# A change to a kernel

A Trainium2 kernel in raw Bass. Each change is traced through the code before it is run; then its result is given, and at the end why.

## The inputs

From the reference program:

~~~python
kernel_name = 'mk_adj_resnorm_d2_adj_r2_625ab3'
~~~

The reference program's inputs, by name, type and shape:

~~~text
x: float32 [8, 1024, 256]
adj: float32 [8, 1024, 1024]
L0_gnn_W1: float32 [512, 256]
L0_gnn_b1: float32 [512]
L0_gnn_gamma: float32 [512]
L0_gnn_beta: float32 [512]
L0_gnn_W2: float32 [256, 512]
L0_gnn_b2: float32 [256]
L1_gnn_W: float32 [256, 512]
~~~

## The kernel

This version passes the check below. Parts that the changes do not touch are left out, as marked.

~~~python
from contextlib import ExitStack
import concourse.bass as bass
from concourse import mybir
F32 = mybir.dt.float32
F32R = mybir.dt.float32r
BF16 = mybir.dt.bfloat16
ALU = mybir.AluOpType
ACT = mybir.ActivationFunctionType
P = 128
NORM_EPS = 1e-5
DEG_EPS = 1e-6
TINY = 1.1754944e-38
# ... lines 13 to 21 stand in the diff
    "VM": (5, 1, 3, 5, 1, 3, 5, 1),
    "L": (2, 3, 4, 5, 0, 1, 2, 3),
}
SPLIT = 4096.0
# ... lines 26 to 39 stand in the diff
    DH = W1.shape[0]
    NT = C // P
    ND = D // P
    NH = DH // P
    CH = 512
    NCH = C // CH
    assert NCH == 2 and NT == 8 and ND == 2 and NH == 4
    Q = 32
    NB = P // Q
    RB = C // NB
# ... lines 50 to 55 stand in the diff
    def add_set(name, part):
        tb = TRANSPOSE_BANKS[0 if name == "bW2" else len(set_of) % 2]
        set_of[name, part] = tb, sum(other == tb for other, _ in set_of.values())
# ... lines 59 to 72 left out
    turn = [0]
    def add_job(stage, tile):
        if stage in PRODUCT_BANKS:
            bank = PRODUCT_BANKS[stage][tile]
        else:
            bank = TRANSPOSE_BANKS[turn[0] % 2]
            turn[0] += 1
        bank_of[stage, tile] = bank
        nth[stage, tile] = fills[bank]
        fills[bank] += 1
    for e in range(NT):
# ... lines 84 to 98 stand in the diff
    for i in range(NT + 1):
        if i < NT:
            add_job("TX", i)
# ... lines 102 to 107 left out
    with ctx:
        at = [(nc.sbuf_base + 63) // 64 * 64]
        def place(name, shape, dt, offset=None):
            n = 4 if dt != BF16 else 2
            for d in shape[1:]:
                n *= d
            if offset is None:
                offset = at[0]
                at[0] += (n + 63) // 64 * 64
            return nc.alloc_sbuf_tensor_at(name, shape, dt, offset=offset), offset, offset + (n + 63) // 64 * 64
        raw, raw_at, _ = place("raw", [P, NT, C], F32)
        H, H_at, _ = place("H", [P, NT, C], F32R)
        adjT, _, _ = place("adjT", [P, NT, C], F32)
        HT, HT_at, _ = place("HT", [P, NT, C], F32R)
        x_hi, _, _ = place("x_hi", [P, NT, DP], F32R)
        x_lo, x_lo_at, _ = place("x_lo", [P, NT, D], F32R)
        m_hi, m_hi_at, _ = place("m_hi", [P, NT, D], F32R)
        m_lo, m_lo_at, _ = place("m_lo", [P, NT, D], F32R)
        x_in, _, _ = place("x_in", [P, NT, D], F32)
        xres, xres_at, _ = place("xres", [P, NT, D], F32)
        w_row, _, _ = place("w_row", [P, C], F32)
# ... lines 129 to 152 stand in the diff
        assert nxt <= x_lo_at + 4 * NT * D
        WL_cross = [x_hi[:, 2 * d:2 * d + 2, 0:D] for d in range(ND)]
        x1_high = [x_hi[:, 2 * ND + n, 0:D] for n in range(X1_SLOTS)]
        x1_low, _, nxt = place("x1_low", [P, X1_SLOTS, D], F32R, H_at + 4 * C * X1_IN_H)
        x1_cross, _, nxt = place("x1_cross", [P, X1_SLOTS, D], F32R, nxt)
        assert nxt <= H_at + 4 * C * NT and 2 * ND + X1_SLOTS <= NT
        W1n, _, nxt = place("W1n", [P, NH, D], F32, m_hi_at)
        W2n, _, nxt = place("W2n", [P, ND, DH], F32, nxt)
# ... lines 161 to 173 stand in the diff
        assert NT >= 2 * NH and at[0] <= nc.sbuf_usable_end, (at[0], nc.sbuf_usable_end)
        psum = ctx.enter_context(nc.psum_tensor("bank", [P, N_BANKS, 512], F32))
        banks = [psum[:, n, :] for n in range(N_BANKS)]
        def sem(name):
            return ctx.enter_context(nc.semaphore(name))
        bank_full = [sem(f"bank_full{n}") for n in range(N_BANKS)]
        bank_empty = [sem(f"bank_empty{n}") for n in range(N_BANKS)]
        raw_loaded = [sem(f"raw_loaded{n}") for n in range(NT // 2)]
        adjB_loaded = [sem(f"adjB_loaded{n}") for n in range(NT)]
        first_rows_loaded = [sem(f"first_rows_loaded{n}") for n in range(NT)]
        first_x_loaded = [sem(f"first_x_loaded{n}") for n in range(NT // 2)]
        adjT_ready, first_x_hi = (sem(n) for n in ("adjT_ready", "first_x_hi"))
        x_loaded, w_loaded, W2_loaded, W1_loaded, WL_loaded, gamma_loaded, beta_loaded, bias_loaded, table_loaded = (
# ... lines 187 to 192 stand in the diff
        q_hi_done, q_split, y_ones = (sem(n) for n in ("q_hi_done", "q_split", "y_ones"))
# ... lines 194 to 202 stand in the diff
            sem(n) for n in ("WL_high_done", "WL_scaled", "WL_low_done", "WL_cross_done"))
        x1_high_done, x1_scaled, x1_cross_done = (sem(n) for n in ("x1_high_done", "x1_scaled", "x1_cross_done"))
        shift_1_done, shift_o_done, mean_1_scaled, mean_o_scaled = (
            sem(n) for n in ("shift_1_done", "shift_o_done", "mean_1_scaled", "mean_o_scaled"))
        deg_done, rdeg_done, o_done, sum_done = (sem(n) for n in ("deg_done", "rdeg_done", "o_done", "sum_done"))
        norms = ("h", "1", "o")
        stats_done = sem("stats_done")
# ... lines 210 to 216 stand in the diff
            return banks[bank_of[stage, tile]]
        def full(stage, tile, b):
            n = bank_of[stage, tile]
            return bank_full[n], b * fills[n] + (setup_fills[n] + nth[stage, tile] + 1)
        def emptied(stage, tile, b):
            n = bank_of[stage, tile]
            return bank_empty[n], b * fills[n] + (setup_empties[n] + nth[stage, tile] + 1)
        def free(stage, tile, b):
            n = bank_of[stage, tile]
            return bank_empty[n], b * fills[n] + (setup_empties[n] + nth[stage, tile])
        def set_full(name, part):
            tb, turn = set_of[name, part]
            return bank_full[tb], turn + 1
        def set_empty(name, part):
            tb, turn = set_of[name, part]
            return bank_empty[tb], turn + 1
        def set_bank(name, part):
            return banks[set_of[name, part][0]]
        def fills_bank(ins, stage, tile):
            ins.then_inc(bank_full[bank_of[stage, tile]], 1)
        def empties_bank(ins, stage, tile):
            ins.then_inc(bank_empty[bank_of[stage, tile]], 1)
# ... lines 239 to 242 left out
        def store_run(queue, t, a):
            n = a * RB + t * Q
            queue.dma_start(out[B - 1, n:n + Q, :], xres[a * Q:(a + 1) * Q, t, :]).then_inc(out_stored, 16)
        block = ctx.enter_context(nc.Block())
        @block.sync
        def _(sp):
# ... lines 249 to 257 stand in the diff
                                     .rearrange("(t r) e -> r t e", r=Q)).then_inc(raw_loaded[j], 16)
            def load_first_rows(t):
                sp.dma_start(raw[:, t, :], adj[0, t * P:(t + 1) * P, :]).then_inc(first_rows_loaded[t], 16)
# ... lines 261 to 286 left out
            sp.dma_start(W1n[:, :, :], W1.rearrange("(t p) d -> p t d", p=P)).then_inc(W1_loaded, 16)
            load_first_rows(7)
# ... lines 289 to 299 stand in the diff
                    load_x(b + 1)
                    load_graph(b + 1)
                    for t in range(NT):
                        sp.wait_ge(H_ready, (b + 1) * NT + t + 1)
# ... lines 304 to 323 left out
            sp.wait_ge(out_stored, OUT_0 + OUT_B * (B - 2) + 16 * NB * (NT // 2 + 1))
        @block.gpsimd
        def _(pool):
            nc.gpsimd.memset(ident[:, :], 0.0).then_inc(ident_zero, 1)
# ... lines 328 to 333 stand in the diff
                                    base=0, pattern=[[-1, P]], channel_multiplier=1).then_inc(ident_ready, 1)
            def split_x(b):
                pool.wait_ge(x_hi_done, b)
# ... lines 337 to 346 stand in the diff
                add_b2(b)
            def add_b2(b):
# ... lines 349 to 352 left out
            def shift_of(norm, which, rstd, shift, scaled, done, i, b):
                pool.wait_ge(rstd_done[norm], b * NT + i + 1)
                nc.gpsimd.tensor_tensor(shift[:, i:i + 1], mv[:, which, i, 0:1], rstd[:, i:i + 1], ALU.mult)                  .then_inc(scaled, 1)
# ... lines 356 to 365 stand in the diff
                                            ALU.subtract).then_inc(q_split, 1)
                for d in range(ND):
# ... lines 368 to 395 left out
        @block.scalar
        def _(act):
# ... lines 398 to 403 stand in the diff
                act.wait_ge(x_loaded, b * IN_B)
                nc.scalar.activation(x_hi[:, :, 0:D], x_in[:, :, :], ACT.Copy).then_inc(x_hi_done, 1)
            def split_first_x_hi(j):
                act.wait_ge(first_x_loaded[j], 16)
                nc.scalar.activation(x_hi[:, 2 * j:2 * j + 2, 0:D], x_in[:, 2 * j:2 * j + 2, :], ACT.Copy)\
                  .then_inc(first_x_hi, 1)
            def take_weight(name, part, target):
                act.wait_ge(*set_full(name, part))
                nc.scalar.activation(target, set_bank(name, part)[:, :], ACT.Copy)\
                  .then_inc(bank_empty[set_of[name, part][0]], 1)
            def scale_W2(part):
# ... lines 415 to 423 stand in the diff
                act.wait_ge(rBe_ready, b * NT + (e + 1 if stage == "S1" else NT))
                nc.scalar.activation(m_hi[:, e, :], bank(stage, e)[:, 0:D], ACT.Identity, scale=rBe[:, e:e + 1])\
                  .then_inc(m_hi_done, 1)
            def root(norm, which, std, i, b):
                act.wait_ge(var_done[norm], b * NT + i + 1)
                nc.scalar.activation(std[:, i:i + 1], mv[:, which, i, 1:2], ACT.Sqrt, bias=eps_c)\
                  .then_inc(std_done[norm], 1)
# ... lines 431 to 435 left out
            def take_set(name, part):
                if name == "W1":
                    take_weight("W1", part, W1T[:, part, :])
                elif name == "WL":
                    take_weight("WL", part, WLT[:, part, :])
                elif name == "W2":
# ... lines 442 to 448 stand in the diff
                take_adjT(c, 0)
                if c in BETWEEN:
# ... lines 451 to 456 left out
                if c == NT - 2:
                    for d in range(ND):
                        act.wait_ge(*set_empty("W1", d))
                        nc.scalar.activation(W1_high[:, d, :], W1T[:, d, :], ACT.Copy, scale=ROUND_DOWN)\
                          .then_inc(W1_high_done, 1)
            for e in range(NT):
# ... lines 463 to 513 stand in the diff
                for d in range(ND):
                    nc.scalar.activation(WL_high[:, d, :], WLT[:, d, :], ACT.Copy, scale=ROUND_DOWN)\
                      .then_inc(WL_high_done, 1)
                for d in range(ND):
                    nc.scalar.activation(WL_cross[d], WLT[:, d, :].rearrange("p (a c) -> p a c", a=2), ACT.Copy,
                                         scale=ROUND_DOWN / SPLIT).then_inc(WL_scaled, 1)
                def centre_rows(norm, rstd, shift, done, i):
                    act.wait_ge(done, b * NT + i + 1)
                    nc.scalar.activation(xres[:, i, :], xres[:, i, :], ACT.Identity,
                                         scale=rstd[:, i:i + 1], bias=shift[:, i:i + 1]).then_inc(normed[norm], 1)
# ... lines 524 to 530 left out
                for i in range(NT):
                    root("1", 1, std_1, i, b)
                    if i > 0:
                        centre_rows("1", rstd_1, shift_1, shift_1_done, i - 1)
# ... lines 535 to 540 stand in the diff
                        centre_rows("1", rstd_1, shift_1, shift_1_done, NT - 1)
                    act.wait_ge(*full("V", i, b))
                    empties_bank(nc.scalar.activation(yv[:, i, 0:2 * D], bank("V", i)[:, :], ACT.Copy,
                                                      scale=1.0 + 1.0 / SPLIT), "V", i)
# ... lines 545 to 550 stand in the diff
                        for a in range(NB // 2, NB):
                            store_run(act, NT - 2, a)
                    root("o", 2, std_o, i, b)
# ... lines 554 to 566 left out
        def _(dve):
# ... lines 568 to 575 left out
            def sum_Dn(c, b, into, loaded):
# ... lines 577 to 581 left out
                nc.vector.scalar_tensor_tensor(out=into[:, :], in0=raw[:, c, :], scalar=0.0, in1=w_row[:, :],
                                               op0=ALU.not_equal, op1=ALU.mult,
                                               accum_out=dn[:, c:c + 1]).then_inc(dn_ready, 1)
            def build_rDn(b):
# ... lines 586 to 598 stand in the diff
            def centre(norm, which, rows, rstd, i, b):
                dve.wait_ge(rstd_done[norm], b * NT + i + 1)
                nc.vector.tensor_scalar(rows, rows, mv[:, which, i, 0:1], rstd[:, i:i + 1],
                                        ALU.subtract, ALU.mult).then_inc(normed[norm], 1)
            def moments(norm, which, src, i, b):
                nc.vector.bn_stats(stats[:, i, :], src)
                dve.drain()
                nc.vector.bn_aggr(mv[:, which, i, :], stats[:, i, :]).then_inc(var_done[norm], 1)
# ... lines 607 to 688 left out
            for e in range(N_SIDE, NT):
                take_rBe(e, 0)
                sum_Dn(4 + e - N_SIDE, 0, unread, (first_rows_loaded[4 + e - N_SIDE], 16))
                take_m_lo("S1", e, 0, e)
            for t in range(4 + NT - N_SIDE, NT):
# ... lines 694 to 761 stand in the diff
                    take_m_lo("S3", e, b, NT + e)
                next_Dn((NT - 1,), unread)
# ... lines 764 to 839 left out
        def _(pe):
            mm = nc.tensor.matmul
            pe.wait_ge(ident_ready, 1)
            def transpose_four(name, part, four):
                tb, turn = set_of[name, part]
                if turn > 0:
                    pe.wait_ge(bank_empty[tb], turn)
                for j, src in enumerate(four):
                    last = nc.tensor.transpose(banks[tb][:, j * P:(j + 1) * P], src, ident[:, :])
                last.then_inc(bank_full[tb], 1)
# ... lines 850 to 873 left out
            def s1_step(e, c, b):
# ... lines 875 to 877 left out
                for n, args in enumerate((hi, lo) if c < NT - 1 else (lo, hi)):
                    last = mm(*args, start=(c == 0 and n == 0), stop=(c == NT - 1 and n == 1))
# ... lines 880 to 883 left out
            def transpose_set(name, part):
# ... lines 885 to 891 left out
                elif name == "W2":
                    pe.wait_ge(W2_loaded, 16)
# ... lines 894 to 907 stand in the diff
                transpose_adj(c, 0)
# ... lines 909 to 922 left out
            for e in range(N_SIDE, NT):
                pe.wait_ge(*free("S1", e, 0))
                for c in range(NT):
# ... lines 926 to 932 stand in the diff
                        job = ch * ND + d
                        if k == 0:
                            pe.wait_ge(*free("S2", job, b))
                        for n, m in enumerate((m_hi, m_lo)):
                            last = mm(bank("S2", job)[:, :], m[:, k, d * P:(d + 1) * P],
                                      HT[:, k, ch * CH:(ch + 1) * CH], start=(k == 0 and n == 0),
                                      stop=(k == NT - 1 and n == 1))
                        if k == NT - 1:
                            fills_bank(last, "S2", job)
                for k in range(NT):
                    pe.wait_ge(HT_ready, b * NT + max(NT // NCH, k + 1))
# ... lines 944 to 993 stand in the diff
                    for d in range(ND):
                        last = nc.tensor.transpose(bank("TX", i)[:, d * P:(d + 1) * P],
# ... lines 996 to 1036 left out
def kernel(**inputs):
# ... lines 1038 to 1043 left out
    for name in _INS:
        a = _np.ascontiguousarray(inputs[name])
        arrays[f"in_{name}_dram"] = a
        args.append(nc.dram_tensor(f"in_{name}_dram", a.shape, _mybir.dt.from_np(a.dtype), kind="ExternalInput").ap())
    shape = inputs['x'].shape
    args.append(nc.dram_tensor("out_0_dram", shape, _mybir.dt.from_np(_np.dtype('float32')),
# ... lines 1050 to 1053 left out
~~~

## The check

Each version is built for the chip and then run in the instruction-level simulator with its race detector on. The run must end, and the outputs must be finite and agree with the reference within bounds. A version can fail by a data race, a semaphore race, a deadlock, NaN or inf, wrong values, a read of memory that it has not written, or a refusal by the build. The simulator fills memory that was never written with NaN and refuses most reads of bytes that still belong to an earlier tile.

## Change 1, to the kernel above

~~~diff
--- before.py
+++ after.py
@@ -13,9 +13,9 @@
 PRODUCT_BANKS = {
     "S1": (0, 1, 2, 3, 4, 5, 7, 6),
     "S2": (2, 3, 4, 5),
-    "P": (0, 1, 0, 1, 0, 1, 0, 1),
-    "M": (2, 3, 2, 3, 2, 3, 2, 3),
-    "Q": (4, 5, 4, 5, 4, 5, 4, 5),
+    "P": (0, 6, 2, 0, 6, 4, 2, 0),
+    "M": (1, 7, 3, 1, 7, 5, 3, 1),
+    "Q": (6, 7, 4, 5, 6, 7, 4, 5),
     "S3": (0, 1, 2, 3, 4, 5, 0, 1),
     "S4": (2, 3, 4, 5, 0, 1, 2, 3),
     "V": (4, 0, 2, 4, 0, 2, 4, 0),
@@ -26,14 +26,13 @@
 ROUND_DOWN = 1.0 - 0.5 / SPLIT
 TRANSPOSE_BANKS = (6, 7)
 N_BANKS = 8
-SECOND_CHUNK = {0: (0, 1, 2, 3), 1: (4, 5), 2: (6, 7)}
-LAG_T = 2
-LAG_Q = 3
-H_SLOTS = 3
+Q_FIRST = 5
+T_SLOTS = 3
 FIRST_DN_AT = (4, 6)
 X1_SLOTS = 3
 H_EARLY = 5
 X1_IN_H = 6
+DN_IN_Q = {5: (0,), 6: (1,)}
 DN_BEFORE = {4: (4,), 5: (5,), 7: (6,)}
 def graph_net(nc, x, adj, W1, b1, gamma, beta, W2, b2, WL, out):
     B, C, D = x.shape
@@ -50,6 +49,8 @@
     assert RB == Q * NT
     DP = D + 2
     YP = 2 * D + 1
+    NJ = NCH * NH
+    NSQ = NCH * (NH - 1)
     BETWEEN = {1: ("gamma",), NT - 3: ("W1", "W1"), NT - 2: ("W2", "W2"), NT - 1: ("WL", "WL")}
     N_SIDE = TRANSPOSE_BANKS[0]
     set_of = {}
@@ -84,15 +85,11 @@
         add_job("S1", e)
     for j in range(NCH * ND):
         add_job("S2", j)
-    for s in range(NT + LAG_Q):
-        if s < NT:
-            add_job("M", s)
-            add_job("P", s)
-        if 0 <= s - LAG_Q < NT - 1:
-            add_job("Q", s - LAG_Q)
-        if 0 <= s - LAG_T < NT:
-            add_job("TH", s - LAG_T)
-    add_job("Q", NT - 1)
+    for j in range(NJ):
+        add_job("P", j)
+        add_job("M", j)
+    for i in range(NT):
+        add_job("Q", i)
     for stage in ("S3", "S4"):
         for e in range(NT):
             add_job(stage, e)
@@ -129,24 +126,27 @@
         W1_high, _, _ = place("W1_high", [P, ND, DH], F32R)
         W1_low, _, _ = place("W1_low", [P, ND, DH], F32R)
         W1_cross, _, _ = place("W1_cross", [P, ND, DH], F32R)
-        gW2T, _, _ = place("gW2T", [P, NH, D], F32)
+        gW2T, _, _ = place("gW2T", [P, NH, D + 1], F32)
         WLT, _, _ = place("WLT", [P, ND, 2 * D], F32)
-        b1_row, _, _ = place("b1_row", [P, DH], F32)
+        ssum_0, _, _ = place("ssum_0", [P, CH], F32)
         b2_row, _, _ = place("b2_row", [P, D], F32)
         bW2_row, _, _ = place("bW2_row", [P, D], F32)
         q_f32, q_at, _ = place("q_f32", [P, 2, D], F32)
         ident, _, _ = place("ident", [P, P], F32)
         small, _, _ = place("small", [P, 24, NT], F32)
         z_high, _, nxt = place("z_high", [P, ND, C], F32R, raw_at)
+        z_f32, _, _ = place("z_f32", [P, ND, C], F32, nxt)
         z_low, _, nxt = place("z_low", [P, ND, C], F32R, nxt)
         z_cross, _, nxt = place("z_cross", [P, ND, C], F32R, nxt)
-        hrow, _, nxt = place("hrow", [P, H_SLOTS, DH], F32, nxt)
-        xnT, _, nxt = place("xnT", [P, NH, P], F32, nxt)
+        hpre, hpre_at, nxt = place("hpre", [P, T_SLOTS, CH], F32, nxt)
+        ssum_1, _, nxt = place("ssum_1", [P, CH], F32, nxt)
+        ssum = (ssum_0, ssum_1)
+        hT, _, _ = place("hT", [P, NH, C], F32, m_hi_at)
         assert nxt <= raw_at + 4 * NT * C
         adjB, _, _ = place("adjB", [P, NT, NB, RB], F32, raw_at)
         yv, _, nxt = place("yv", [P, NT, YP], F32, HT_at)
         o_f32, _, nxt = place("o_f32", [P, 2, D], F32, nxt)
-        unread_Q, _, _ = place("unread_Q", [P, C], BF16, m_lo_at + 4 * D * (NT - 2))
+        unread_Q, _, _ = place("unread_Q", [P, C], BF16, hpre_at + 4 * CH * (T_SLOTS - 1))
         unread, _, _ = place("unread", [P, C], BF16, q_at)
         WL_high, _, nxt = place("WL_high", [P, ND, 2 * D], F32R, x_lo_at)
         WL_low, _, nxt = place("WL_low", [P, ND, 2 * D], F32R, nxt)
@@ -161,13 +161,16 @@
         WLn, _, nxt = place("WLn", [P, ND, 2 * D], F32, nxt)
         beta_row, _, nxt = place("beta_row", [P, DH], F32, nxt)
         bW2_wide, _, nxt = place("bW2_wide", [P, ND, P], F32, nxt)
-        gamma_n, _, _ = place("gamma_n", [P, P], F32, nxt)
+        gamma_n, _, nxt = place("gamma_n", [P, P], F32, nxt)
+        mean_n, _, nxt = place("mean_n", [P, P], F32, nxt)
+        assert nxt <= m_lo_at + 4 * NT * D and m_lo_at == m_hi_at + 4 * NT * D
+        W2_mean = ssum_0[:, 0:D]
         W1T, _, _ = place("W1T", [P, ND, DH], F32, xres_at)
         def col(n):
             return small[:, n, :]
         (dn, dn_pos, dn_safe, dn_inv, rDn, be_safe, rBe, deg_safe, rdeg, std_h, rstd_h, std_1, rstd_1,
-         std_o, rstd_o, gb, rDn_main, rDn_cross, shift_h, shift_1, shift_o) = (col(n) for n in (*range(16), *range(18, 23)))
-        gamma_c, bW2_c, eps_c = gb[:, 0:NH], gb[:, NH:NH + ND], small[:, 16, 0:1]
+         std_o, rstd_o, gb, shift_1, shift_o) = (col(n) for n in (*range(16), 18, 19))
+        gamma_c, b1_c, bW2_c, eps_c = gb[:, 0:NH], gb[:, NH:2 * NH], small[:, 20, 0:ND], small[:, 16, 0:1]
         zero_c = small[:, 23, 0:1]
         stats, _, _ = place("stats", [P, NT, 6], F32)
         mv, _, _ = place("mv", [P, 3, NT, 2], F32)
@@ -187,6 +190,8 @@
             sem(n) for n in ("x_loaded", "w_loaded", "W2_loaded", "W1_loaded", "WL_loaded",
                               "gamma_loaded", "beta_loaded", "bias_loaded",
                               "table_loaded"))
+        row_stored, row_loaded = sem("row_stored"), sem("row_loaded")
+        rDn_dram = nc.dram_tensor("rDn_row", [C], F32)
         ident_zero, ident_ready, zero_ready, eps_ready, ones_ready, x_split, x_hi_done, xb_part, xb_ready = (
             sem(n) for n in ("ident_zero", "ident_ready", "zero_ready", "eps_ready", "ones_ready", "x_split", "x_hi_done",
                              "xb_part", "xb_ready"))
@@ -194,9 +199,12 @@
         H_ready, HT_ready, dn_ready, rDn_part, rDn_ready = (
             sem(n) for n in ("H_ready", "HT_ready", "dn_ready", "rDn_part", "rDn_ready"))
         be_done, rBe_ready, m_hi_done = (sem(n) for n in ("be_done", "rBe_ready", "m_hi_done"))
-        relu_done = sem("relu_done")
-        z_high_done, z_high_scaled, z_cross_done, shift_done = (
-            sem(n) for n in ("z_high_done", "z_high_scaled", "z_cross_done", "shift_done"))
+        relu_done, squared, squares_summed, msq_done = (
+            sem(n) for n in ("relu_done", "squared", "squares_summed", "msq_done"))
+        mean_ready, unit_ready, W2_mean_done, W2_centred = (
+            sem(n) for n in ("mean_ready", "unit_ready", "W2_mean_done", "W2_centred"))
+        z_high_done, z_high_scaled, z_low_done, z_cross_done = (
+            sem(n) for n in ("z_high_done", "z_high_scaled", "z_low_done", "z_cross_done"))
         W1_high_done, W1_low_done, W1_cross_done = (
             sem(n) for n in ("W1_high_done", "W1_low_done", "W1_cross_done"))
         WL_high_done, WL_scaled, WL_low_done, WL_cross_done = (
@@ -210,7 +218,7 @@
         var_done = {n: sem(f"var_done_{n}") for n in norms}
         std_done = {n: sem(f"std_done_{n}") for n in norms}
         rstd_done = {n: sem(f"rstd_done_{n}") for n in norms}
-        normed = {n: sem(f"normed_{n}") for n in norms}
+        normed = {n: sem(f"normed_{n}") for n in ("1", "o")}
         W2T_scaled, bW2_summed, bW2_wide_done = sem("W2T_scaled"), sem("bW2_summed"), sem("bW2_wide_done")
         out_stored = sem("out_stored")
         def bank(stage, tile):
@@ -249,9 +257,10 @@
             def load_graph(b):
                 for j in range(NT // 2):
                     if j == 0:
-                        sp.wait_ge(*full("P", NT - 1, b - 1))
+                        sp.wait_ge(*full("M", NJ - 1, b - 1))
                     elif j == NT // 2 - 1:
                         sp.wait_ge(*full("Q", NT - 1, b - 1))
+                        sp.wait_ge(dn_ready, b * NT + len(DN_IN_Q))
                     for a in range(NB):
                         sp.dma_start(raw[a * Q:(a + 1) * Q, 2 * j:2 * j + 2, :],
                                      adj[b, a * RB + 2 * j * Q:a * RB + (2 * j + 2) * Q, :]
@@ -289,11 +298,10 @@
             sp.dma_start(W2n[:, :, :], W2.rearrange("(t p) d -> p t d", p=P)).then_inc(W2_loaded, 16)
             sp.dma_start(beta_row[:, :], beta.partition_broadcast(P)).then_inc(beta_loaded, 16)
             sp.dma_start(WLn[:, :, :], WL.rearrange("(t p) d -> p t d", p=P)).then_inc(WL_loaded, 16)
-            sp.dma_start(b1_row[:, :], b1.partition_broadcast(P)).then_inc(bias_loaded, 16)
             sp.dma_start(b2_row[:, :], b2.partition_broadcast(P)).then_inc(bias_loaded, 16)
             def graph(b, more, first):
                 if more:
-                    sp.wait_ge(dn_ready, b * NT + NT)
+                    sp.wait_ge(*emptied("S2", NCH * ND - 1, b))
                     load_w(b + 1)
                     sp.wait_ge(xb_ready, b * NT + NT)
                     sp.wait_ge(x_split, b * NT + NT)
@@ -328,6 +336,8 @@
             nc.gpsimd.memset(x_hi[:, :, D:DP].bitcast(F32), 1.0).then_inc(ones_ready, 1)
             nc.gpsimd.memset(eps_c, NORM_EPS).then_inc(eps_ready, 1)
             nc.gpsimd.memset(zero_c, 0.0).then_inc(zero_ready, 1)
+            nc.gpsimd.memset(mean_n[:, :], 1.0 / DH).then_inc(mean_ready, 1)
+            nc.gpsimd.memset(gW2T[:, :, D:D + 1], 1.0 / DH).then_inc(unit_ready, 1)
             pool.wait_ge(zero_ready, 1)
             pool.wait_ge(ident_zero, 1)
             nc.gpsimd.affine_select(out=ident[:, :], in_=ident[:, :], compare_op=ALU.not_equal, fill=1.0,
@@ -337,10 +347,11 @@
                 for t in range(NT):
                     nc.gpsimd.tensor_tensor(x_lo[:, t, :], x_in[:, t, :], x_hi[:, t, 0:D].bitcast(F32), ALU.subtract)\
                       .then_inc(x_split, 1)
-            for j in range(NT // 2):
-                pool.wait_ge(first_x_loaded[j], 16)
-            pool.wait_ge(bias_loaded, 16 * 2)
-            pool.wait_ge(z_cross_done, ND)
+            pool.wait_ge(W2_mean_done, 1)
+            for k in range(NH):
+                nc.gpsimd.tensor_tensor(gW2T[:, k, 0:D], gW2T[:, k, 0:D], W2_mean, ALU.subtract).then_inc(W2_centred, 1)
+            pool.wait_ge(bias_loaded, 16)
+            pool.wait_ge(rDn_ready, 1)
             def residual(b):
                 for t in range(NT):
                     nc.gpsimd.tensor_tensor(xres[:, t, :], x_in[:, t, :], x_in[:, t, :], ALU.add).then_inc(xb_part, 1)
@@ -356,10 +367,17 @@
                 pool.wait_ge(scaled, b * NT + i + 1)
                 nc.gpsimd.tensor_tensor(shift[:, i:i + 1], zero_c, shift[:, i:i + 1], ALU.subtract).then_inc(done, 1)
             def graph(b, more):
-                for d in range(ND):
-                    pool.wait_ge(*emptied("S2", ND + d, b))
-                    nc.gpsimd.tensor_tensor(z_cross[:, d, CH:2 * CH], z_high[:, d, CH:2 * CH].bitcast(F32),
-                                            z_low[:, d, CH:2 * CH].bitcast(F32), ALU.subtract).then_inc(z_cross_done, 1)
+                for ch in range(NCH):
+                    cols = slice(ch * CH, (ch + 1) * CH)
+                    for d in range(ND):
+                        pool.wait_ge(z_low_done, b * (NCH * ND) + ch * ND + d + 1)
+                        nc.gpsimd.tensor_tensor(z_cross[:, d, cols], z_high[:, d, cols].bitcast(F32),
+                                                z_low[:, d, cols].bitcast(F32), ALU.subtract).then_inc(z_cross_done, 1)
+                for j in range(NJ):
+                    if j % NH > 0:
+                        pool.wait_ge(squared, b * NJ + j + 1)
+                        nc.gpsimd.tensor_tensor(ssum[j // NH][:, :], ssum[j // NH][:, :], hpre[:, j % T_SLOTS, :], ALU.add)\
+                          .then_inc(squares_summed, 1)
                 for i in range(NT):
                     pool.wait_ge(q_hi_done, b * NT + i + 1)
                     nc.gpsimd.tensor_tensor(x_lo[:, i, :], q_f32[:, i % 2, :], x_hi[:, i, 0:D].bitcast(F32),
@@ -398,6 +416,7 @@
             act.dma_start(x_in[:, 0:2, :], x[0, 0:2 * P, :].rearrange("(t p) d -> p t d", p=P))\
                .then_inc(first_x_loaded[0], 16)
             act.dma_start(gamma_n[0:NH, :], gamma.rearrange("(k p) -> k p", p=P)).then_inc(gamma_loaded, 16)
+            act.dma_start(gamma_n[NH:2 * NH, :], b1.rearrange("(k p) -> k p", p=P)).then_inc(gamma_loaded, 16)
             act.wait_ge(eps_ready, 1)
             nc.scalar.activation(small[:, 17, 0:1], eps_c, ACT.Sqrt).then_inc(table_loaded, 1)
             def split_x_hi(b):
@@ -415,9 +434,9 @@
                 act.wait_ge(*set_empty("gamma", 0))
                 act.wait_ge(*set_full("W2", part))
                 k = 2 * part
-                nc.scalar.activation(gW2T[:, k, :], set_bank("W2", part)[:, 0:D], ACT.Copy,
+                nc.scalar.activation(gW2T[:, k, 0:D], set_bank("W2", part)[:, 0:D], ACT.Copy,
                                      scale=gamma_c[:, k:k + 1]).then_inc(W2T_scaled, 1)
-                nc.scalar.activation(gW2T[:, k + 1, :], set_bank("W2", part)[:, D:2 * D], ACT.Copy,
+                nc.scalar.activation(gW2T[:, k + 1, 0:D], set_bank("W2", part)[:, D:2 * D], ACT.Copy,
                                      scale=gamma_c[:, k + 1:k + 2]).then_inc(bank_empty[set_of["W2", part][0]], 1)
             def take_m_hi(stage, e, b, n):
                 act.wait_ge(*full(stage, e, b))
@@ -442,7 +461,7 @@
                     scale_W2(part)
                 else:
                     act.wait_ge(*set_full("gamma", 0))
-                    nc.scalar.activation(gamma_c, set_bank("gamma", 0)[:, 0:NH], ACT.Copy)\
+                    nc.scalar.activation(gb, set_bank("gamma", 0)[:, 0:2 * NH], ACT.Copy)\
                       .then_inc(bank_empty[set_of["gamma", 0][0]], 1)
             split_first_x_hi(0)
             for c in range(NT):
@@ -463,51 +482,63 @@
                 take_m_hi("S1", e, 0, e)
                 if e == 0:
                     act.wait_ge(*set_full("bW2", 0))
+                    nc.scalar.activation(W2_mean, set_bank("bW2", 0)[:, D:2 * D], ACT.Copy).then_inc(W2_mean_done, 1)
                     nc.scalar.activation(bW2_row[:, :], set_bank("bW2", 0)[:, 0:D], ACT.Copy)\
                       .then_inc(bank_empty[set_of["bW2", 0][0]], 1)
             act.wait_ge(W1_low_done, ND)
             nc.scalar.activation(xres[:, :, :], x_in[:, :, :], ACT.Copy, scale=2.0).then_inc(xb_part, NT)
+            def store_rDn(b):
+                act.wait_ge(rDn_ready, b + 1)
+                act.wait_ge(row_loaded, b * 16)
+                act.dma_start(rDn_dram.rearrange("(t p) -> p t", p=P), rDn, allow_slow_non_contiguous=True).then_inc(row_stored, 16)
+            def load_rDn_row(b):
+                act.wait_ge(row_stored, b * 16 + 16)
+                act.dma_start(w_row[:, :], rDn_dram[:].partition_broadcast(P)).then_inc(row_loaded, 16)
+            act.wait_ge(rDn_ready, 1)
+            act.dma_start(rDn_dram.rearrange("(t p) -> p t", p=P), rDn, allow_slow_non_contiguous=True).then_inc(row_stored, 16)
+            load_rDn_row(0)
             def graph(b, more):
                 def take_z_high(ch, d):
                     cols = slice(ch * CH, (ch + 1) * CH)
-                    act.wait_ge(*full("S2", ch * ND + d, b))
-                    nc.scalar.activation(z_high[:, d, cols], bank("S2", ch * ND + d)[:, :], ACT.Copy,
+                    act.wait_ge(*emptied("S2", ch * ND + d, b))
+                    nc.scalar.activation(z_high[:, d, cols], z_f32[:, d, cols], ACT.Copy,
                                          scale=ROUND_DOWN).then_inc(z_high_done, 1)
-                    nc.scalar.activation(z_cross[:, d, cols], bank("S2", ch * ND + d)[:, :], ACT.Copy,
+                    nc.scalar.activation(z_cross[:, d, cols], z_f32[:, d, cols], ACT.Copy,
                                          scale=SPLIT * ROUND_DOWN).then_inc(z_high_scaled, 1)
-                def centre_h(i):
-                    act.wait_ge(shift_done, b * NT + i + 1)
-                    nc.scalar.activation(hrow[:, i % H_SLOTS, :], hrow[:, i % H_SLOTS, :], ACT.Identity,
-                                         scale=rstd_h[:, i:i + 1], bias=shift_h[:, i:i + 1])\
-                      .then_inc(normed["h"], 1)
+                def add_b1(j):
+                    act.wait_ge(*full("P", j, b))
+                    if j >= T_SLOTS and (j - T_SLOTS) % NH > 0:
+                        act.wait_ge(squares_summed, b * NSQ + (j - T_SLOTS) // NH * (NH - 1) + (j - T_SLOTS) % NH)
+                    elif j >= T_SLOTS:
+                        act.wait_ge(relu_done, b * NJ + j - T_SLOTS + 1)
+                    empties_bank(nc.scalar.activation(hpre[:, j % T_SLOTS, :], bank("P", j)[:, :], ACT.Identity,
+                                                      scale=1.0 + 1.0 / SPLIT, bias=b1_c[:, j % NH:j % NH + 1]), "P", j)
+                def take_relu(j):
+                    act.wait_ge(*emptied("M", j, b))
+                    nc.scalar.activation(hT[:, j % NH, j // NH * CH:(j // NH + 1) * CH], hpre[:, j % T_SLOTS, :], ACT.Relu)\
+                      .then_inc(relu_done, 1)
+                def square_mean(i):
+                    act.wait_ge(*full("Q", i, b))
+                    nc.scalar.activation(mv[:, 0, i, 0:1], bank("Q", i)[:, D:D + 1], ACT.Square).then_inc(msq_done, 1)
                 def take_x_hi(i):
                     act.wait_ge(*emptied("Q", i, b))
                     nc.scalar.activation(x_hi[:, i, 0:D], q_f32[:, i % 2, :], ACT.Copy).then_inc(q_hi_done, 1)
                 act.wait_ge(HT_ready, b * NT + NT)
                 act.wait_ge(dn_ready, b * NT + NT)
-                take_z_high(0, 0)
-                take_z_high(0, 1)
-                for s in range(NT + LAG_Q):
-                    if s == max(SECOND_CHUNK):
-                        take_z_high(1, 0)
-                    if 0 <= s - 1 < NT:
-                        root("h", 0, std_h, s - 1, b)
-                    if s == max(SECOND_CHUNK):
-                        take_z_high(1, 1)
-                    if s == 1:
-                        centre_h(0)
-                    if 0 <= s - LAG_T < NT:
-                        act.wait_ge(*full("TH", s - LAG_T, b))
-                        empties_bank(nc.scalar.activation(xnT[:, :, :].rearrange("p k c -> p (k c)"),
-                                                          bank("TH", s - LAG_T)[:, :], ACT.Copy), "TH", s - LAG_T)
-                    if s < NT:
-                        act.wait_ge(*emptied("P", s, b))
-                        nc.scalar.activation(hrow[:, s % H_SLOTS, :], hrow[:, s % H_SLOTS, :], ACT.Relu)\
-                          .then_inc(relu_done, 1)
-                    if 1 <= s - 1 < NT:
-                        centre_h(s - 1)
-                    if s > LAG_Q:
-                        take_x_hi(s - LAG_Q - 1)
+                for d in range(ND):
+                    take_z_high(0, d)
+                for d in range(ND):
+                    take_z_high(1, d)
+                    add_b1(d)
+                for j in range(NJ):
+                    take_relu(j)
+                    if j + ND < NJ:
+                        add_b1(j + ND)
+                for i in range(NT):
+                    square_mean(i)
+                    if i > 0:
+                        take_x_hi(i - 1)
+                    root("h", 0, std_h, i, b)
                 take_x_hi(NT - 1)
                 for e in range(NT):
                     take_m_hi("S3", e, b, NT + e)
@@ -535,6 +566,8 @@
                     if NT - 4 <= i < NT - 1:
                         take_x1(i - (NT - 4))
                 for i in range(NT):
+                    if more and i == NT - 3:
+                        store_rDn(b + 1)
                     if i + 3 < NT:
                         take_x1(i + 3)
                     if i == 1:
@@ -545,6 +578,7 @@
                 if more:
                     act.wait_ge(*full("VM", NT - 1, b))
                     split_x_hi(b + 1)
+                    load_rDn_row(b + 1)
                 for i in range(NT):
                     if not more and i == NT - 1:
                         act.wait_ge(normed["o"], (B - 1) * NT + NT - 1)
@@ -586,13 +620,10 @@
                 dve.wait_ge(dn_ready, b * NT + NT)
                 nc.vector.tensor_scalar(dn_pos, dn, 0.0, None, ALU.is_gt).then_inc(rDn_part, 1)
                 nc.vector.tensor_scalar(dn_safe, dn, TINY, None, ALU.max).then_inc(rDn_part, 1)
-                dve.wait_ge(rDn_part, b * 4 + 2)
+                dve.wait_ge(rDn_part, b * 3 + 2)
                 nc.vector.reciprocal(dn_inv, dn_safe).then_inc(rDn_part, 1)
-                dve.wait_ge(rDn_part, b * 4 + 3)
-                nc.vector.tensor_tensor(rDn, dn_inv, dn_pos, ALU.mult).then_inc(rDn_part, 1)
-                dve.wait_ge(rDn_part, b * 4 + 4)
-                nc.vector.tensor_scalar(rDn_main, rDn, 1.0 + 1.0 / SPLIT, None, ALU.mult).then_inc(rDn_ready, 1)
-                nc.vector.tensor_scalar(rDn_cross, rDn, -1.0 / SPLIT, None, ALU.mult).then_inc(rDn_ready, 1)
+                dve.wait_ge(rDn_part, b * 3 + 3)
+                nc.vector.tensor_tensor(rDn, dn_inv, dn_pos, ALU.mult).then_inc(rDn_ready, 1)
             def inverse_root(norm, std, rstd, i, b):
                 dve.wait_ge(std_done[norm], b * NT + i + 1)
                 nc.vector.reciprocal(rstd[:, i:i + 1], std[:, i:i + 1]).then_inc(rstd_done[norm], 1)
@@ -694,68 +725,70 @@
                 sum_Dn(t, 0, unread, (first_rows_loaded[t], 16))
             build_rDn(0)
             def graph(b, more):
-                dve.wait_ge(bias_loaded, 16 * 2)
-                dve.wait_ge(rDn_ready, b * 2 + 2)
+                dve.wait_ge(rDn_ready, b + 1)
+                def scale_z(ch, d):
+                    cols = slice(ch * CH, (ch + 1) * CH)
+                    dve.wait_ge(*full("S2", ch * ND + d, b))
+                    dve.wait_ge(row_loaded, b * 16 + 16)
+                    empties_bank(nc.vector.tensor_tensor(z_f32[:, d, cols], bank("S2", ch * ND + d)[:, :],
+                                                         w_row[:, cols], ALU.mult), "S2", ch * ND + d)
                 def take_z_low(ch, d):
                     cols = slice(ch * CH, (ch + 1) * CH)
                     dve.wait_ge(z_high_scaled, b * (NCH * ND) + ch * ND + d + 1)
+                    nc.vector.scalar_tensor_tensor(
+                        out=z_low[:, d, cols], in0=z_f32[:, d, cols], scalar=SPLIT,
+                        in1=z_cross[:, d, cols].bitcast(F32), op0=ALU.mult, op1=ALU.subtract).then_inc(z_low_done, 1)
+                def subtract_cross(j):
+                    dve.wait_ge(*full("M", j, b))
+                    dve.wait_ge(*emptied("P", j, b))
                     empties_bank(nc.vector.scalar_tensor_tensor(
-                        out=z_low[:, d, cols], in0=bank("S2", ch * ND + d)[:, :], scalar=SPLIT,
-                        in1=z_cross[:, d, cols].bitcast(F32), op0=ALU.mult, op1=ALU.subtract), "S2", ch * ND + d)
+                        out=hpre[:, j % T_SLOTS, :], in0=bank("M", j)[:, :], scalar=-1.0 / SPLIT,
+                        in1=hpre[:, j % T_SLOTS, :], op0=ALU.mult, op1=ALU.add), "M", j)
+                def square(j):
+                    f, ch = j % NH, j // NH
+                    h = hT[:, f, ch * CH:(ch + 1) * CH]
+                    dve.wait_ge(relu_done, b * NJ + j + 1)
+                    if j == 0:
+                        dve.wait_ge(W2_centred, NH)
+                    nc.vector.tensor_tensor(hpre[:, j % T_SLOTS, :] if f > 0 else ssum[ch][:, :], h, h, ALU.mult)\
+                      .then_inc(squared, 1)
                 def take_q(i):
-                    dve.wait_ge(*full("Q", i, b))
+                    dve.wait_ge(msq_done, b * NT + i + 1)
+                    nc.vector.scalar_tensor_tensor(out=mv[:, 0, i, 1:2], in0=bank("Q", i)[:, D + 1:D + 2],
+                                                   scalar=mv[:, 0, i, 0:1], in1=mv[:, 0, i, 0:1],
+                                                   op0=ALU.max, op1=ALU.subtract).then_inc(var_done["h"], 1)
+                    inverse_root("h", std_h, rstd_h, i, b)
+                    dve.wait_ge(rstd_done["h"], b * NT + i + 1)
                     if i >= 2:
                         dve.wait_ge(q_split, b * NT + i - 1)
-                    empties_bank(nc.vector.tensor_tensor(q_f32[:, i % 2, :], bank("Q", i)[:, 0:D],
-                                                         bW2_row[:, :], ALU.add), "Q", i)
+                    empties_bank(nc.vector.scalar_tensor_tensor(
+                        out=q_f32[:, i % 2, :], in0=bank("Q", i)[:, 0:D], scalar=rstd_h[:, i:i + 1],
+                        in1=bW2_row[:, :], op0=ALU.mult, op1=ALU.add), "Q", i)
+                for d in range(ND):
+                    scale_z(0, d)
                 for d in range(ND):
                     take_z_low(0, d)
-                    dve.wait_ge(*emptied("S2", d, b))
-                    nc.vector.tensor_tensor(z_cross[:, d, 0:CH], z_high[:, d, 0:CH].bitcast(F32),
-                                            z_low[:, d, 0:CH].bitcast(F32), ALU.subtract).then_inc(z_cross_done, 1)
-                def moments_h(i):
-                    dve.wait_ge(relu_done, b * NT + i + 1)
-                    moments("h", 0, hrow[:, i % H_SLOTS, :], i, b)
-                def shift_of(i):
-                    inverse_root("h", std_h, rstd_h, i, b)
-                    dve.wait_ge(rstd_done["h"], b * NT + i + 1)
-                    nc.vector.tensor_scalar(shift_h[:, i:i + 1], mv[:, 0, i, 0:1], rstd_h[:, i:i + 1], -1.0,
-                                            ALU.mult, ALU.mult).then_inc(shift_done, 1)
-                for s in range(NT + LAG_Q):
-                    if s in (1, 2):
-                        moments_h(s - 1)
-                    if s < NT:
-                        dve.wait_ge(*full("M", s, b))
-                        empties_bank(nc.vector.scalar_tensor_tensor(
-                            out=hrow[:, s % H_SLOTS, :], in0=bank("M", s)[:, :], scalar=rDn_cross[:, s:s + 1],
-                            in1=b1_row[:, :], op0=ALU.mult, op1=ALU.add), "M", s)
-                    if 2 < s <= NT:
-                        moments_h(s - 1)
-                    if s == 1:
-                        shift_of(0)
-                    if s == max(SECOND_CHUNK):
-                        take_z_low(1, 0)
-                    if s < NT:
-                        dve.wait_ge(*full("P", s, b))
-                        dve.wait_ge(*emptied("M", s, b))
-                        empties_bank(nc.vector.scalar_tensor_tensor(
-                            out=hrow[:, s % H_SLOTS, :], in0=bank("P", s)[:, :], scalar=rDn_main[:, s:s + 1],
-                            in1=hrow[:, s % H_SLOTS, :], op0=ALU.mult, op1=ALU.add), "P", s)
-                    if 1 < s <= NT:
-                        shift_of(s - 1)
-                    if s == max(SECOND_CHUNK):
-                        take_z_low(1, 1)
-                    if s > LAG_Q:
-                        take_q(s - LAG_Q - 1)
+                for d in range(ND):
+                    scale_z(1, d)
+                for d in range(ND):
+                    take_z_low(1, d)
+                    subtract_cross(d)
+                for j in range(NJ):
+                    square(j)
+                    if j + ND < NJ:
+                        subtract_cross(j + ND)
                 def next_Dn(tiles, into):
                     if more:
                         for c in tiles:
                             sum_Dn(c, b + 1, into, (raw_loaded[c // 2], (b + 1) * IN_B))
-                next_Dn((0,), unread_Q)
-                take_q(NT - 1)
-                next_Dn((1, 2, 3), unread_Q)
+                if more:
+                    dve.wait_ge(squares_summed, b * NSQ + NSQ)
+                for i in range(NT):
+                    take_q(i)
+                    next_Dn(DN_IN_Q.get(i, ()), unread_Q)
                 if more:
                     dve.wait_ge(q_split, b * NT + NT)
+                next_Dn((2, 3), unread)
                 for e in range(NT):
                     if e in DN_BEFORE:
                         next_Dn(DN_BEFORE[e], unread)
@@ -894,14 +927,24 @@
                     transpose_four("W2", part, [W2n[:, o, k * P:(k + 1) * P]
                                                 for k in (2 * part, 2 * part + 1) for o in range(ND)])
                 elif name == "gamma":
-                    pe.wait_ge(gamma_loaded, 16)
+                    pe.wait_ge(gamma_loaded, 32)
                     tb, turn = set_of["gamma", 0]
                     pe.wait_ge(bank_empty[tb], turn)
-                    nc.tensor.transpose(banks[tb][:, 0:NH], gamma_n[0:NH, :], ident[0:NH, 0:NH])\
+                    nc.tensor.transpose(banks[tb][:, 0:2 * NH], gamma_n[0:2 * NH, :], ident[0:2 * NH, 0:2 * NH])\
                       .then_inc(bank_full[tb], 1)
                 else:
                     pe.wait_ge(bW2_wide_done, ND)
-                    transpose_four("bW2", 0, [bW2_wide[:, o, :] for o in range(ND)])
+                    pe.wait_ge(mean_ready, 1)
+                    for part in range(NH // 2):
+                        pe.wait_ge(*set_empty("W2", part))
+                    pe.wait_ge(W2T_scaled, NH // 2)
+                    tb, turn = set_of["bW2", 0]
+                    pe.wait_ge(bank_empty[tb], turn)
+                    for k in range(NH):
+                        mm(banks[tb][:, D:2 * D], mean_n[:, :], gW2T[:, k, 0:D], start=(k == 0), stop=(k == NH - 1))
+                    for o in range(ND):
+                        last = nc.tensor.transpose(banks[tb][:, o * P:(o + 1) * P], bW2_wide[:, o, :], ident[:, :])
+                    last.then_inc(bank_full[tb], 1)
             pe.wait_ge(ones_ready, 1)
             for c in range(NT):
                 pe.wait_ge(first_rows_loaded[c], 16)
@@ -926,7 +969,6 @@
                     if e == N_SIDE and c == NT - 3:
                         transpose_set("bW2", 0)
                     s1_step(e, c, 0)
-            pe.wait_ge(W2T_scaled, NH // 2)
             def graph(b, more):
                 def s2_step(ch, k):
                     for d in range(ND):
@@ -944,50 +986,46 @@
                     pe.wait_ge(*emptied("S1", k, b))
                     s2_step(0, k)
                 pe.wait_ge(HT_ready, b * NT + NT)
+                for k in range(NT):
+                    s2_step(1, k)
+                for j in range(NJ):
+                    ch, f = j // NH, j % NH
+                    nodes, feats = slice(ch * CH, (ch + 1) * CH), slice(f * P, (f + 1) * P)
+                    if j == 0:
+                        pe.wait_ge(W1_cross_done, ND)
+                    pe.wait_ge(*free("P", j, b))
+                    if f == 0:
+                        pe.wait_ge(z_low_done, b * (NCH * ND) + (ch + 1) * ND)
+                    for d in range(ND):
+                        mm(bank("P", j)[:, :], W1_high[:, d, feats], z_high[:, d, nodes], start=(d == 0), stop=False)
+                        last = mm(bank("P", j)[:, :], W1_low[:, d, feats], z_low[:, d, nodes],
+                                  start=False, stop=(d == ND - 1))
+                    fills_bank(last, "P", j)
+                    pe.wait_ge(*free("M", j, b))
+                    if f == 0:
+                        pe.wait_ge(z_cross_done, b * (NCH * ND) + (ch + 1) * ND)
+                    for d in range(ND):
+                        last = mm(bank("M", j)[:, :], W1_cross[:, d, feats], z_cross[:, d, nodes],
+                                  start=(d == 0), stop=(d == ND - 1))
+                    fills_bank(last, "M", j)
                 def take_product_Q(i):
+                    ch, n = i // (NT // NCH), i % (NT // NCH)
                     pe.wait_ge(*free("Q", i, b))
-                    pe.wait_ge(*emptied("TH", i, b))
+                    pe.wait_ge(relu_done, b * NJ + (ch + 1) * NH)
+                    if i == 0:
+                        pe.wait_ge(unit_ready, 1)
+                        pe.wait_ge(W2_centred, NH)
                     for k in range(NH):
-                        last = mm(bank("Q", i)[:, 0:D], xnT[:, k, :], gW2T[:, k, :],
-                                  start=(k == 0), stop=(k == NH - 1))
-                    fills_bank(last, "Q", i)
-                def transpose_hidden(i):
-                    pe.wait_ge(*free("TH", i, b))
-                    pe.wait_ge(normed["h"], b * NT + i + 1)
-                    for k in range(NH):
-                        last = nc.tensor.transpose(bank("TH", i)[:, k * P:(k + 1) * P],
-                                                   hrow[:, i % H_SLOTS, k * P:(k + 1) * P], ident[:, :])
-                    fills_bank(last, "TH", i)
+                        mm(bank("Q", i)[:, 0:D + 1], hT[:, k, i * P:(i + 1) * P], gW2T[:, k, :],
+                           start=(k == 0), stop=(k == NH - 1))
+                    pe.wait_ge(squares_summed, b * NSQ + (ch + 1) * (NH - 1))
+                    fills_bank(mm(bank("Q", i)[:, D + 1:D + 2], ssum[ch][:, n * P:(n + 1) * P], gW2T[:, 0, D:D + 1],
+                                  start=True, stop=True), "Q", i)
+                for i in range(Q_FIRST):
+                    take_product_Q(i)
                 def last_of_Q(c):
-                    i = NT - LAG_Q + c
-                    if i < NT:
-                        take_product_Q(i)
-                    if i + 1 < NT:
-                        transpose_hidden(i + 1)
-                for s in range(NT):
-                    for k in SECOND_CHUNK.get(s, ()):
-                        s2_step(1, k)
-                    if s < NT:
-                        pe.wait_ge(*free("M", s, b))
-                        if s == 0:
-                            pe.wait_ge(W1_cross_done, ND)
-                        if s % (CH // P) == 0:
-                            pe.wait_ge(z_cross_done, b * (NCH * ND) + (s // (CH // P) + 1) * ND)
-                        nodes = slice(s * P, (s + 1) * P)
-                        for d in range(ND):
-                            last = mm(bank("M", s)[:, :], z_cross[:, d, nodes], W1_cross[:, d, :],
-                                      start=(d == 0), stop=(d == ND - 1))
-                        fills_bank(last, "M", s)
-                        pe.wait_ge(*free("P", s, b))
-                        for d in range(ND):
-                            mm(bank("P", s)[:, :], z_high[:, d, nodes], W1_high[:, d, :], start=(d == 0), stop=False)
-                            last = mm(bank("P", s)[:, :], z_low[:, d, nodes], W1_low[:, d, :],
-                                      start=False, stop=(d == ND - 1))
-                        fills_bank(last, "P", s)
-                    if s >= LAG_Q:
-                        take_product_Q(s - LAG_Q)
-                    if s >= LAG_T:
-                        transpose_hidden(s - LAG_T)
+                    if Q_FIRST + c < NT:
+                        take_product_Q(Q_FIRST + c)
                 def transpose_x1(i):
                     pe.wait_ge(*free("TX", i, b))
                     pe.wait_ge(normed["1"], b * NT + i + 1)
~~~

### Trace

1. Hunks, in order.
- Banks and constants: new bank tuples for P, M and Q; lags replaced by `Q_FIRST = 5`, `T_SLOTS = 3`, `DN_IN_Q`. TH jobs go; P and M become (chunk, feature) jobs.
- Places: `gW2T` gains a column; `b1_row` becomes `ssum_0`; `z_f32`, `hpre`, `ssum_1` lie in raw; `hT` lies over m_hi/m_lo; `mean_n`, `W2_mean` and new `small` columns appear.
- Semaphores: `row_*`, `squared`, `squares_summed`, `msq_done`, `z_low_done`, the W2 centring set; DRAM `rDn_row`.
- SP: new waits in `load_graph`, and before `load_w`.
- Pool: two memsets, W2 centring, z_cross, square sums.
- ACT: b1 through gamma_n, rDn store and reload, split from z_f32, add_b1, relu, mean squared.
- DVE: shorter `build_rDn`, scale_z, subtract_cross, square, variance, rstd folded into take_q.
- PE: mean matmul in the bW2 set, transposed hidden product, Q with 257+1 columns.

2. Overlay sizes. raw is 32768 bytes: z_high 8192, z_low 8192, z_cross 8192, hpre 3*2048, ssum_1 2048; exactly 32768. At m_hi: W1n 4096 + W2n 4096 + WLn 4096 + beta_row 2048 + bW2_wide 1024 + gamma_n 512 + mean_n 512 = 16384, and `hT` is 4*1024*4 = 16384. Both asserts hold with equality.

3. Total space. Main buffers: 131072 (raw, H, adjT, HT) + 8256 (x_hi) + 40960 + 4096 (w_row) + 12288 (W1 parts) + 4160 (gW2T, 4112 rounded) + 4096 + 2048 (ssum_0) + 2048 (b2, bW2) + 2048 + 512 + 768 + 192 + 192 = 212736. The Trainium skill gives about 208 KiB usable, 212992. Growth is only 64 bytes and 256 remain before the unseen `sbuf_base`. A small build risk stays open.

4. `z_f32` is placed at `nxt` without advancing it, so it equals z_low's bytes. Is it destroyed too early? `take_z_low` waits `z_high_scaled`, after both ACT reads of z_f32, and then works element for element in place. ScalarE is strict FIFO, and the second ACT instruction carries the count. The old code's z_high reads rested on the same count. No conflict.

5. Does scale_z write raw[2,3] while raw still has readers? It waits full S2, and PE's last k waited `HT_ready` NT; `rDn_ready` closes sum_Dn. Safe.

6. w_row now carries w and then the rDn row. The row load waits row_stored, which follows rDn_ready, hence all sum_Dn reads. `load_w(b + 1)` waits `emptied("S2", 3, b)`; DVE empties S2 in order, so all four scale_z reads are over. Reload b+1 again follows rDn_ready b+2. The rDn store of b+1 waits `row_loaded, b * 16` with its own b, so the DRAM row is free.

Row order `(t p)` is column t*128+p, the same pairing the old code used with `rDn_main[:, s]` and nodes s*128 on. Correct for either raw layout.

7. Counts of build_rDn: is_gt, max, reciprocal make 3 per batch; the waits are b*3+2 and b*3+3; rDn_ready is one per batch. DVE waits b+1. Consistent.

8. Pipeline by hand. DVE: scale_z(0,0), (0,1), low(0,0), (0,1), scale_z(1,0), (1,1), low(1,0), subtract_cross(0). ACT: high(0,*), high(1,0), add_b1(0), high(1,1), add_b1(1). add_b1(0) needs P0, which needs z_low_done 2: already given. M0 needs z_cross_done 2 from Pool. Then low(1,1) follows high(1,1). No cycle.

Banks: P0..P7 on 0,6,2,0,6,4,2,0; M on 1,7,3,1,7,5,3,1. P3 waits P0 emptied, P4 waits P1 emptied. add_job order P, M, then Q matches PE order.

9. hpre slots. add_b1(3), slot 0: `relu_done` >= 1. add_b1(4), slot 1: squares_summed >= 1, Pool's add for j=1. add_b1(5): 2. add_b1(6): 3. add_b1(7), slot 1, prior j=4: relu_done >= 5, since square(4) goes to ssum_1. Pool adds at j=1,2,3,5,6,7, six = NSQ. DVE square(1) needs relu(1), which ACT issues before add_b1(3); add_b1(4) then finds its sum. No deadlock.

10. hT over m_hi/m_lo: relu(0) follows emptied M0, and M0 follows every S2 matmul in PE order. S3's take_m_hi comes after take_x_hi(7), hence after Q7. DVE's squares precede through squares_summed. No race.

11. W2 centring. PE waits both W2 sets emptied and W2T_scaled 2, then accumulates into bank 6 columns 256..511; the two transposes follow in columns 0..255. Their first_mm clears bits, not data, as the Trainium skill says of PSUM, and the mean group has ended. mean_n lies in m_lo[7], written only after S1 job 7, which PE issues later. W2_mean is in ssum_0; square(0) waits W2_centred 4. Pool's rewrite of gW2T follows W2_mean_done. All closed.

12. Arithmetic. (h - mean)·gW2 equals h·(gW2 - column mean); column D gives the mean, D+1 the mean square from ssum times 1/DH. `max` then `subtract` gives a variance never below zero. The late `start=True` on column D+1 clears bits of finished columns only. b1 is now per partition, so a bias column suits add_b1; signs 1+1/SPLIT and -1/SPLIT are kept.

13. Q bank sharing: ACT reads column D, then msq_done lets DVE read, so the two engines do not meet in one bank. ACT's order square_mean(i), take_x_hi(i-1), root(i) agrees with DVE: take_q(i-1) needs no ACT step later than root(i-1). PE's Q5..Q7 within S3 need x tiles 0..2, available by then. Each DVE instruction has at most one PSUM input.

14. unread_Q is hpre slot 2: DVE waits squares_summed NSQ first. SP reloads raw[6,7] only after Q7 and dn_ready + 2, counting tiles 0 and 1. raw[0..5] reload after M7, the last reader of z. Tiles 2 and 3 use `unread` over q_f32 after q_split NT. Closed.

15. Removed Pool waits on first_x_loaded and z_cross_done: batch 0's xres comes from ACT, which waited the loads. bias_loaded is now 16 for one DMA; gamma_loaded 32 for two, waited in full. gb is 8 wide; bW2_c moved to column 20. store_rDn at i=5 waits rDn_ready b+2; the line that calls build_rDn(b+1) is left out, so that placement is not decided here.

16. Weighing. No printed line gives a fault. The riskiest new access is the w_row reuse, closed by `row_loaded` together with `emptied("S2", NCH * ND - 1, b)`. What remains is the unseen place of build_rDn and the thin SBUF margin. The forecast is a pass.

Verdict before the run: it passes the check (chance of passing: 78 in 100).

### Result

The version failed with a data race.

~~~text
RaceCondition: Single-core race (core 0)
READ(ssum_0_65) without proper synchronization with prior op WRITE(ssum_0_65) which is Pool instruction #29, but this READ is only synchronized with Pool instructions through #26.
Prior Instruction I-682 :  PL TensorTensor wait:S[squared]>=R[Pool_tmp_679] out=[dt.float32@ssum_0_65_set:[[512, 128], [1, 512]]] in=[dt.float32@ssum_0_65_set:[[512, 128], [1, 512]], dt.float32@hpre_75_set+512:[[1536, 128], [1, 512]]] op=AluOpType.add  update:S[squares_summed]++1
Current Instruction I-686 :  PL TensorTensor wait:S[squared]>=R[Pool_tmp_683] out=[dt.float32@ssum_0_65_set:[[512, 128], [1, 512]]] in=[dt.float32@ssum_0_65_set:[[512, 128], [1, 512]], dt.float32@hpre_75_set+1024:[[1536, 128], [1, 512]]] op=AluOpType.add  update:S[squares_summed]++1
~~~

## Trying a fix

The message names two Pool additions on `ssum_0`. I-682 takes `hpre` at offset 512, slot 1, so it is `j = 1`; I-686 takes offset 1024, slot 2, so it is `j = 2`. The second reads the sum that the first writes, yet waits only for `squared`, a count from DVE that says nothing of Pool #29. Its order reaches no further than Pool #26. The change set this off with its in-place addition into `ssum[j // NH]`, repeated for `j` = 1, 2, 3 and again for 5, 6, 7. The Trainium skill's GPSIMD page says that completion does not hold back the next Pool instruction. Each addition must therefore wait for the one before it; `squares_summed` already counts them, three per chunk and six per batch. One wait in the loop mends both chunks.

~~~diff
--- before.py
+++ after.py
@@ -376,4 +376,5 @@
                 for j in range(NJ):
                     if j % NH > 0:
+                        pool.wait_ge(squares_summed, b * NSQ + j // NH * (NH - 1) + j % NH - 1)
                         pool.wait_ge(squared, b * NJ + j + 1)
                         nc.gpsimd.tensor_tensor(ssum[j // NH][:, :], ssum[j // NH][:, :], hpre[:, j % T_SLOTS, :], ALU.add)\
~~~

In batch 0 the new waits ask for 0, 1, 2, 3, 4, 5, exactly the additions issued before each one, and `b * NSQ` adds six per batch. All were issued earlier on Pool, so no cycle arises, and no increment or byte is added. The other new in-place Pool lines, the W2 centring, touch a separate `k` each. What remains is a fault further on that this stop hid, mainly `store_rDn` against the unprinted call of `build_rDn`. A pass is likely. Chance of passing: 79 in 100.

The patched version passed the check.

The run confirms that the missing order between Pool's additions was the whole failure in the simulator; the patched version was not run on a chip. The wait cures it and keeps the change. "Each addition must therefore wait for the one before it" is too wide: at j=1 no addition of the same batch precedes, and at j=5 the earlier ones of the batch went to the other chunk's sum. There the wait is more than the data needs.

## Why change 1 failed

The deciding rule is the race message's own: a read must be synchronized with the prior write even on one engine, so a wait on the producer of the new addend does not cover the accumulator. At j=1 and j=5 the prior writer of the sum is DVE, and `squared` covers it. Before the change Pool kept no running sum; DVE took the hidden rows' statistics with `bn_stats`.

Harm on a chip is not shown. Both additions start at partition 0, so each Q7 core rereads its own partitions, while the stale reads that the Trainium skill's GPSIMD reference reports are of partitions that a different core wrote.

The trace in hindsight. Step 9 went wrong. It counted `squares_summed` (six adds, NSQ) and tested it as a release of hpre slots and as a deadlock risk, but never asked what orders one Pool add after the previous one on the same `ssum` bytes. Queue order was silently taken as enough. Step 16's "No printed line gives a fault" inherits this.

Asking at j=2 which semaphore the add at j=1 raises, and who waits for it, would have shown the gap. The kernel's own habit also pointed there: in `shift_of` Pool runs `pool.wait_ge(scaled, b * NT + i + 1)` before rereading `shift`, its own result, and it waits on `ident_zero` before rewriting `ident`.

To carry over. When a change adds an in-place accumulation on one engine (TensorE's matmuls into PSUM apart), find for each trip that rereads the engine's own sum an explicit drain in between or a wait that covers the previous trip's completion, on its own semaphore or on a count that is raised only after it; a wait on the producer of the new addend does not by itself order the accumulator.
